# A change to a kernel

A Trainium2 kernel in raw Bass. Each change is traced through the code before it is run; then its result is given, and at the end why.

## The inputs

From the reference program:

~~~python
kernel_name = 'mk_adj_resnorm_d4_adj_r2_aa1e63'
~~~

The reference program's inputs, by name, type and shape:

~~~text
x: float32 [2048, 256]
adj: float32 [2048, 2048]
L0_gnn_W: float32 [8, 256, 32]
L0_gnn_b: float32 [8, 32]
L1_gnn_W: float32 [256, 1024]
L1_gnn_a: float32 [4, 512, 1]
L2_gnn_W1: float32 [512, 256]
L2_gnn_b1: float32 [256]
L2_gnn_W2: float32 [512, 256]
L2_gnn_b2: float32 [256]
L3_gnn_W: float32 [256, 256]
~~~

## The kernel

This version passes the check below. Parts that the changes do not touch are left out, as marked.

~~~python
import math
from contextlib import ExitStack
import concourse.bass as bass
from concourse import mybir
def graph_stack(nc, x_in, xt_in, adj_in, w0_in, b0_in, w1_in, a_in, w2a_in, b1_in, w2b_in, b2_in, w3_in, out):
    F32, F16, BF16 = mybir.dt.float32, mybir.dt.float16, mybir.dt.bfloat16
    ALU, ACT, AX = mybir.AluOpType, mybir.ActivationFunctionType, mybir.AxisListType
    P = 128
    N, D = x_in.shape
    T = N // P
    H, A2 = a_in.shape[0], a_in.shape[1]
    K2 = D // P
    R = 4
    CH = 2 * R * P
    BANKS = CH // P
    SLOTS = 4
    GROUPS = (N // CH) * H
    STEPS = GROUPS * T
    PW = D + 2
    WS = 64.0
    LCAP = 6 * math.log(2.0)
    SLOPE = 0.01
    EPS = 1e-5
    AHEAD = 3
    WARM = 36
    FRONT = 192
    POOL_LOWS = 6
    NL = 16
    LW = N // (NL // 2)
    JH = T // 2
    FIRST_LOADS = (0, 2, 1, 3)
    ctx = ExitStack()
    with ctx:
        def sb(name, shape, dt):
            return ctx.enter_context(nc.sbuf_tensor(name, shape, dt))
        def sem(name):
            return ctx.enter_context(nc.semaphore(name))
        adj = sb("adj", [P, T, N], BF16)
        x = sb("x", [P, T, D], F32)
        arena = sb("arena", [P, 2 * T * H * PW // 2], F32)
        w0 = sb("w0", [P, 2, K2, D], F16)
        w1 = sb("w1", [P, 2, K2, H * D], F16)
        w2a = sb("w2a", [P, 2, K2, 2 * D], F16)
        w2b = sb("w2b", [P, 2, K2, 2 * D], F16)
        w3 = sb("w3", [P, 2, K2, D], F16)
        rho = sb("rho", [P, 2, CH], F32)
        ring_a = sb("ring_a", [P, SLOTS, CH], F32)
        ring_hl = sb("ring_hl", [P, SLOTS, 2, CH], F16)
        ident = sb("ident", [P, P], F16)
        ident_f = sb("ident_f", [P, P], F32)
        head_of = sb("head_of", [P, H], F32)
        stat = sb("stat", [P, R, 6], F32)
        stat_end = sb("stat_end", [P, 2, 6], F32)
        mv = sb("mv", [P, R, 2], F32)
        veps = sb("veps", [P, R], F32)
        rstd = sb("rstd", [P, R], F32)
        epsv = sb("epsv", [P, 1], F32)
        capv = sb("capv", [P, 1], F32)
        y = sb("y", [P, BANKS, D], F32)
        dsel = sb("dsel", [P, H], F32)
        dcol = sb("dcol", [P, 1], F32)
        held = sb("held", [P, 1], F32)
        total = sb("total", [P, R, D], F32)
        b12 = w0[:, :, :, :].rearrange("p a k f -> p (a k f)").bitcast(F32).rearrange("p (a f) -> p a f", a=2)
        warm = y[:, 0, 0:P // 2].bitcast(F16)
        neghalf = sb("neghalf", [P, T], F32)
        deg = sb("deg", [P, T], F32)
        degp = sb("degp", [P, T], F32)
        dis = sb("dis", [P, T], F32)
        disw = sb("disw", [P, T], F32)
        dis2w = sb("dis2w", [P, T], F32)
        wa = sb("wa", [P, K2, 2, H], F32)
        was = sb("was", [P, 2, K2, 2, H], F16)
        sd = sb("sd", [P, 2, H, T], F32)
        dall = sd[:, 1, :, :].rearrange("p h t -> p t h")
        dmx = sb("dmx", [P, H], F32)
        dmb = sb("dmb", [P, H], F32)
        bias_g = sb("bias_g", [P, H], F32)
        bias_b = sb("bias_b", [P, H], F32)
        gam = sb("gam", [P, H, T], F32)
        shift = sb("shift", [P, H, T], F32)
        rden = sb("rden", [P, BANKS], F32)
        ps = ctx.enter_context(nc.psum_tensor("ps", [P, 8, 512], F32))
        s_dram = nc.dram_tensor("s_scratch", [H, N], F32, kind="Internal").ap()
        def part(base, words, dt, text, **kw):
            v = base[:, words[0]:words[1]]
            if dt is not F32:
                v = v.bitcast(dt)
            return v.rearrange(text, **kw) if text else v
        LOW, ROW = D, 2 * D + 8
        PSET = T * ROW // 2
        pset = [part(arena, (s * PSET, (s + 1) * PSET), F16, "p (t f) -> p t f", t=T) for s in range(2)]
        own = part(arena, (2 * PSET, 2 * PSET + T * D), F32, "p (t f) -> p t f", t=T)
        hid = part(arena, (2 * PSET + T * D, 2 * PSET + 2 * T * D), F32, "p (t f) -> p t f", t=T)
        STAGES = 4
        SW = JH * LW
        stage = part(arena, (PSET, PSET + STAGES * SW), F32, "p (s w) -> p s w", s=STAGES)
        w1f = part(arena, (PSET + STAGES * SW, PSET + STAGES * SW + K2 * H * D), F32, "p (k h f) -> p k h f", k=K2, h=H)
        o = PSET + STAGES * SW + K2 * H * D
        w1ff = w1f.rearrange("p k h f -> p k (h f)")
        xts = part(arena, (PSET + STAGES * SW, PSET + STAGES * SW + T * D), F32, "p (t c) -> p t c", t=T)
        abc = part(arena, (o, o + H * A2), F32, "p (h s f) -> p h s f", h=H, s=2)
        VW = T * H * PW // 2
        val = [part(arena, (s * VW, (s + 1) * VW), F16, "p (t h f) -> p t h f", t=T, h=H) for s in range(2)]
        a_flat = ring_a[:, :, :].rearrange("p a c -> p (a c)")
        bias0 = part(a_flat, (3 * CH, 3 * CH + D), F32, None)
        xs = part(a_flat, (0, R * D), F16, "p (s q f) -> p s q f", s=R, q=2)
        w0f = part(a_flat, (R * D, R * D + K2 * D), F32, "p (k f) -> p k f", k=K2)
        t_flat = total[:, :, :].rearrange("p r f -> p (r f)")
        w3f = part(t_flat, (0, K2 * D), F32, "p (k f) -> p k f", k=K2)
        r_flat = rho[:, :, :].rearrange("p a c -> p (a c)")
        w2f = part(t_flat, (0, 4 * D), F32, "p (s k f) -> p k s f", s=2, k=K2)
        SROWS = H * T
        srow = r_flat[0:SROWS, 0:P]
        prod = part(a_flat, (2 * CH, 2 * CH + H * D), F32, "p (h f) -> p h f", h=H)
        xg = part(y[:, :, :].rearrange("p a f -> p (a f)"), (0, BANKS * D), F16, "p (s q f) -> p s q f", s=BANKS, q=2)
        sd_bank = ps[:, 7, 0:2 * 2 * H * T].rearrange("p (t b c) -> p t b c", t=T, b=2)
        xt = ring_hl[:, :, :, :].rearrange("p a b c -> p (a b c)").rearrange("p (t c) -> p t c", t=T)
        ld_x = [sem(f"ld_x{i}") for i in range(R)]
        ld_xt = [sem(f"ld_xt{i}") for i in range(7)]
        ld_adj = [sem(f"ld_adj{i}") for i in range(STAGES)]
        ld_w0 = [sem(f"ld_w0{i}") for i in range(K2)]
        ld_w3, ld_w1, ld_w2a, ld_w2b, ld_a, ld_b, ld_b12 = (sem(n) for n in (
            "ld_w3", "ld_w1", "ld_w2a", "ld_w2b", "ld_a", "ld_b", "ld_b12"))
        s_cast, s_cast_act = sem("s_cast"), sem("s_cast_act")
        s_id0, s_id, s_one, s_nh = sem("s_id0"), sem("s_id"), sem("s_one"), sem("s_nh")
        s_wh, s_wl = sem("s_wh"), sem("s_wl")
        s_w0h, s_w0l = sem("s_w0h"), sem("s_w0l")
        s_wsc, s_wlh = sem("s_wsc"), sem("s_wlh")
        s_prod, s_wa, s_wah, s_was = sem("s_prod"), sem("s_wa"), sem("s_wah"), sem("s_was")
        s_xb = sem("s_xb")
        s_hi, s_lo = sem("s_hi"), sem("s_lo")
        s_warm = sem("s_warm")
        s_tc = [sem(f"s_tc{i}") for i in range(2)]
        s_accp, s_sump, s_vp = sem("s_accp"), sem("s_sump"), sem("s_vp")
        s_w, s_ph, s_c = sem("s_w"), sem("s_ph"), sem("s_c")
        s_acc, s_sum, s_half = sem("s_acc"), sem("s_sum"), sem("s_half")
        s_deg, s_degp, s_dis, s_disw = sem("s_deg"), sem("s_degp"), sem("s_dis"), sem("s_disw")
        s_u, s_v, s_h = sem("s_u"), sem("s_v"), sem("s_h")
        s_stat, s_aggr, s_ve, s_rstd, s_norm = (sem(n) for n in ("s_stat", "s_aggr", "s_ve", "s_rstd", "s_norm"))
        s_dmx, s_dmb, s_bias, s_shift, s_gam, s_ones = (sem(n) for n in (
            "s_dmx", "s_dmb", "s_bias", "s_shift", "s_gam", "s_ones"))
        s_ht, s_yh, s_yl = sem("s_ht"), sem("s_yh"), sem("s_yl")
        s_srow, s_sdl = sem("s_srow"), sem("s_sdl")
        s_idf, s_hs, s_turn, s_sr = sem("s_idf"), sem("s_hs"), sem("s_turn"), sem("s_sr")
        ld_rho = [sem(f"ld_rho{i}") for i in range(2)]
        s_dsel, s_dcol, s_cap, s_rx = sem("s_dsel"), sem("s_dcol"), sem("s_cap"), sem("s_rx")
        s_e, s_a, s_ah = sem("s_e"), sem("s_a"), sem("s_ah")
        s_al = sem("s_al")
        s_mm = sem("s_mm")
        s_z = sem("s_z")
        s_rd, s_ev, s_add = sem("s_rd"), sem("s_ev"), sem("s_add")
        s_out = sem("s_out")
        def tiles(eng, lo, hi, body):
            t = lo
            while t % R and t < hi:
                body(t, t % R)
                t += 1
            if hi - t > R:
                with eng.Fori(t // R, hi // R) as r:
                    for u in range(R):
                        body(r * R + u, u)
            else:
                for u in range(t, hi):
                    body(u, u % R)
        def groups(eng, body, after):
            body(0, 0, 0)
            with eng.Fori(0, H - 1) as c:
                body(c * 2 + 1, c, 1)
                body(c * 2 + 2, c + 1, 0)
            body(GROUPS - 1, H - 1, 1)
            after(GROUPS - 1)
        CHUNKS = [(0, 1), (1, 2), (2, 4), (4, 5), (5, 6)] + [(t, t + 2) for t in range(6, T, 2)]
        XT_LOADS = [(0, 1), (1, 2), (2, 4), (4, 6), (6, 8), (8, 12), (12, 16)]
        def xt_loaded(t):
            return ld_xt[next(n for n, (lo, hi) in enumerate(XT_LOADS) if lo <= t < hi)], 16
        def cast_done(n):
            if n < STAGES:
                return (s_cast_act if n % 2 else s_cast), n // 2 + 1
            return s_cast_act, n + 1 - STAGES // 2
        def cast_of(n):
            src = stage[:, n % STAGES, :].rearrange("p (j w) -> p j w", j=JH)
            return adj[:, (n % 2) * JH:(n % 2 + 1) * JH, (n // 2) * LW:(n // 2 + 1) * LW], src
        PLACES = {3: {5: [0], 6: [1, 2], 7: [3, 4], 8: [5, 6], **{t: [t - 2] for t in range(9, T)}},
                  4: {6: [0], 7: [1], 8: [2, 3], 9: [4], 10: [5], 11: [6, 7], 12: [8], 13: [9], 14: [10, 11], 15: [12]}}
        TAKES = {3: {5: [0], 6: [1, 2], 7: [3, 4], 8: [5, 6], **{t: [t - 2] for t in range(9, T)}},
                 4: {4: [0], 5: [1], 6: [2, 3], 7: [4], 9: [5], 10: [6, 7], 11: [8], 12: [9], 14: [10, 11], 15: [12]}}
        LEFT = {3: T - 2, 4: T - 3}
        TURN_OVER = T - 1
        WHOLE = (1, 3)
        def turned(k, t):
            return s_tc[t % 2], 16 * ((k - 1) * T // 2 + t // 2 + 1)
        def prep_bank(k, u):
            return ps[:, 4 + u, :]
        at = bass.ds
        w0r = w0_in.rearrange("(k p) h e -> p k (h e)", p=P)
        block = ctx.enter_context(nc.Block())
        @block.sync
        def _(sp):
            xr = x_in.rearrange("(t p) d -> p t d", p=P)
            for n, (lo, hi) in enumerate(XT_LOADS):
                if n != 1:
                    sp.dma_start(xts[:, lo:hi, :], xt_in[:, lo:hi, :]).then_inc(ld_xt[n], 16)
                if n == 0:
                    sp.dma_start(w0f[:, 1, :], w0r[:, 1, :]).then_inc(ld_w0[1], 16)
            adj_n = adj_in.rearrange("c h p w -> (c h) p w")
            def load_adj(n):
                if n >= STAGES:
                    sp.wait_ge(*cast_done(n - STAGES))
                sp.dma_start(stage[:, n % STAGES, :], adj_n[n]).then_inc(ld_adj[n % STAGES], 16)
            for n in FIRST_LOADS:
                load_adj(n)
            sp.dma_start(bias0, b0_in.rearrange("(a n) -> a n", a=1).partition_broadcast(P)).then_inc(ld_b, 16)
            def load_x(r):
                sp.dma_start(x[:, r * R:(r + 1) * R, :], xr[:, r * R:(r + 1) * R, :]).then_inc(ld_x[r], 16)
            load_x(0)
            load_adj(4)
            load_adj(5)
            load_x(1)
            load_adj(6)
            load_adj(7)
            sp.wait_ge(s_lo, T)
            sp.dma_start(w1f, w1_in.rearrange("(k p) (h f) -> p k h f", p=P, h=H)).then_inc(ld_w1, 16)
            sp.dma_start(abc.rearrange("p h s f -> p (h s f)"),
                         a_in.rearrange("h f a -> a (h f)").partition_broadcast(P)).then_inc(ld_a, 16)
            load_adj(8)
            load_adj(9)
            load_x(2)
            def turn(t):
                if t >= 2:
                    sp.wait_ge(*turned(1, t - 2))
                sp.wait_ge(s_lo, T + t + 1)
                sp.dma_start_transpose(xt[:, t, :].rearrange("p (c i) -> p c i", c=2 * K2),
                                       xg[:, t % BANKS, :, :].rearrange("p q f -> p (q f)")).then_inc(s_tc[t % 2], 16)
            for n in range(10, NL):
                load_adj(n)
                if n == 11:
                    load_x(3)
                turn(n - 10)
            for t in range(NL - 10, T):
                turn(t)
            sp.wait_ge(s_cap, 1)
            sp.dma_start(s_dram.rearrange("h (t p) -> (h t) p", p=P), srow).then_inc(s_srow, 16)
            sp.wait_ge(s_srow, 16)
            def load_rho(h, q):
                sp.dma_start(rho[:, q, :], s_dram[at(h, 1), q * CH:(q + 1) * CH].partition_broadcast(P))\
                  .then_inc(ld_rho[q], 16)
            load_rho(0, 0)
            load_rho(0, 1)
            sp.wait_ge(s_norm, T)
            sp.dma_start(part(t_flat, (0, 4 * D), F32, "p (c f) -> p c f", c=4),
                         w2a_in.rearrange("(c p) f -> p c f", p=P)).then_inc(ld_w2a, 16)
            sp.wait_ge(s_wl, 3)
            sp.dma_start(part(t_flat, (0, 4 * D), F32, "p (c f) -> p c f", c=4),
                         w2b_in.rearrange("(c p) f -> p c f", p=P)).then_inc(ld_w2b, 16)
            sp.wait_ge(s_wl, 4)
            sp.dma_start(w3f, w3_in.rearrange("(k p) f -> p k f", p=P)).then_inc(ld_w3, 16)
            with sp.Fori(1, H) as h:
                for q in range(2):
                    sp.wait_ge(s_a, h * (2 * T) + (q - 1) * T)
                    load_rho(h, q)
            for k in (2, 3, 4):
                if k > 2:
                    sp.wait_ge(s_w, k * T)
                for t in range(T):
                    if t >= 2:
                        sp.wait_ge(*turned(k, t - 2))
                    if k == 2 and t % R == 0:
                        if t // R < SLOTS - 1:
                            sp.wait_ge(s_mm, (GROUPS - 1) * (T - 1) + T - SLOTS + t // R + 1)
                        else:
                            sp.wait_ge(s_z, GROUPS * BANKS)
                    sp.wait_ge(s_lo, k * T + t + 1)
                    sp.dma_start_transpose(xt[:, t, :].rearrange("p (c i) -> p c i", c=2 * K2),
                                           xs[:, t % R, :, :].rearrange("p q f -> p (q f)")).then_inc(s_tc[t % 2], 16)
            def store(t, u):
                sp.wait_ge(s_norm, t + (3 * T + 1))
                sp.dma_start(out.rearrange("(t p) d -> t p d", p=P)[at(t, 1)].rearrange("a p d -> p (a d)"),
                             x[:, at(t, 1), :].rearrange("p a d -> p (a d)")).then_inc(s_out, 16)
            tiles(sp, 0, T, store)
            sp.wait_ge(s_out, 16 * T)
        LAST_BANKS = [*range(R, BANKS), *range(R)]
        prep_w = {0: w0, 2: w2a, 3: w2b, 4: w3}
        def tile_of(buf, t):
            return buf[:, at(t, 1), :].rearrange("p a f -> p (a f)")
        @block.scalar
        def _(act):
            act.dma_start(w0f[:, 0, :], w0r[:, 0, :]).then_inc(ld_w0[0], 16)
            act.dma_start(xts[:, 1:2, :], xt_in[:, 1:2, :]).then_inc(ld_xt[1], 16)
            def w0_hi(kk):
                act.wait_ge(ld_w0[kk], 16)
                nc.scalar.activation(w0[:, 0, kk, :], w0f[:, kk, :], ACT.Copy, scale=WS)\
                  .then_inc(s_wh if kk == K2 - 1 else s_w0h, 1)
            def split_hi(k, t, u, src, ready):
                ready(act)
                if k == 2 and t >= R:
                    act.wait_ge(*turned(2, t - R))
                nc.scalar.activation(xs[:, u, 0, :], tile_of(src, t), ACT.Copy).then_inc(s_hi, 1)
            def take_p(k, t, u):
                act.wait_ge(s_w, t + (k * T + 1))
                b = prep_bank(k, u)
                dst = pset[k % 2][:, at(t, 1), 0:D].rearrange("p a f -> p (a f)")
                src = b[:, D:2 * D] if k in (2, 3) else b[:, 0:D]
                if k == 4:
                    nc.scalar.activation(tile_of(own, t), src, ACT.Copy, scale=dis2w[:, at(t, 1)])
                nc.scalar.activation(dst, src, ACT.Copy, scale=disw[:, at(t, 1)] if k == 4 else 1 / WS)\
                  .then_inc(s_ph, 1)
            def joint(k, src, ready):
                for t in range(AHEAD, T + AHEAD + 1):
                    if t < T:
                        split_hi(k, t, t % R, src, lambda e: ready(e, t))
                    if t - AHEAD > 0:
                        take_p(k, t - AHEAD - 1, (t - AHEAD - 1) % R)
            def w1_hi(kk):
                act.wait_ge(ld_w1, 16)
                ins = nc.scalar.activation(w1[:, 0, kk, :], w1ff[:, kk, :], ACT.Copy, scale=WS)
                if kk == K2 - 1:
                    ins.then_inc(s_wh, 1)
            def turned_hi(lo, hi):
                act.wait_ge(*xt_loaded(lo))
                nc.scalar.activation(xt[:, lo:hi, 0:D], xts[:, lo:hi, :], ACT.Copy).then_inc(s_hi, hi - lo)
            turned_hi(*CHUNKS[0])
            w0_hi(0)
            w0_hi(1)
            turned_hi(*CHUNKS[1])
            turned_hi(*CHUNKS[2])
            turned_after = {0: CHUNKS[3:5], 1: CHUNKS[5:6], 2: CHUNKS[6:7], 3: CHUNKS[7:8]}
            for t in range(T):
                take_p(0, t, t % R)
                for chunk in turned_after.get(t, []):
                    turned_hi(*chunk)
            for n, bi in enumerate((b1_in, b2_in)):
                act.dma_start(b12[:, n, :], bi.rearrange("(a n) -> a n", a=1).partition_broadcast(P)).then_inc(ld_b12, 16)
            def cast_n(n):
                act.wait_ge(ld_adj[n % STAGES], (n // STAGES + 1) * 16)
                nc.scalar.activation(*cast_of(n), ACT.Copy).then_inc(s_cast_act, 1)
            def was_hi():
                act.wait_ge(s_wa, 4 * K2)
                nc.scalar.activation(was[:, 0], wa[:, :, :, :], ACT.Copy, scale=WS).then_inc(s_wah, 1)
            def gat_hi(t):
                act.wait_ge(s_norm, t + 1)
                if t >= BANKS:
                    act.wait_ge(*turned(1, t - BANKS))
                nc.scalar.activation(xg[:, t % BANKS, 0, :], x[:, t, :], ACT.Copy).then_inc(s_hi, 1)
            for n in (1, 3, 4, 5, 6, 7):
                cast_n(n)
            CAST = cast_n
            behind = {3: [(w1_hi, 0), (w1_hi, 1)], 11: [(was_hi,)]}
            for n in range(8, NL):
                behind.setdefault(n - 5, []).append((CAST, n))
            for t in range(T):
                gat_hi(t)
                for step, *n in behind.get(t, []):
                    step(*n)
            def rho_exp(h, q):
                act.wait_ge(ld_rho[q], (h + 1) * 16)
                nc.scalar.activation(rho[:, q, :], rho[:, q, :], ACT.Exp, scale=-(1 - SLOPE),
                                     bias=capv[:, :]).then_inc(s_rx, 1)
            def value_hi(t, u):
                for half in range(2):
                    held_back = isinstance(t, int) and t == R - 1 and half == 1
                    act.wait_ge(s_ht, t * 2 + (half + (4 if held_back else 1)))
                    nc.scalar.activation(
                        val[0][:, at(t, 1), 2 * half:2 * half + 2, 0:D].rearrange("p a h f -> p (a h) f"),
                        ps[:, 2 * u + half, :].rearrange("p (h f) -> p h f", h=2), ACT.Copy, scale=1 / WS)\
                      .then_inc(s_yh, 1)
            for t in range(R - 1):
                value_hi(t, t)
            act.wait_ge(s_turn, 1)
            nc.scalar.activation(srow, ps[0:SROWS, 7, 0:P], ACT.Copy).then_inc(s_sr, 1)
            tiles(act, R - 1, T - 2 * R, value_hi)
            act.wait_ge(s_bias, 2)
            for h in range(H):
                nc.scalar.activation(gam[:, h, :], dall[:, :, h], ACT.Exp, scale=1 - SLOPE, bias=bias_g[:, h:h + 1])\
                  .then_inc(s_gam, 1)
            rho_exp(0, 0)
            def exp_adj(p, h, q, jt):
                if not (isinstance(p, int) and p == 0 and jt < SLOTS):
                    act.wait_ge(s_al, p * T + (jt + 1 - SLOTS))
                act.wait_ge(s_shift, H)
                nc.scalar.activation(ring_a[:, jt % SLOTS, :], adj[:, jt, q * CH:(q + 1) * CH], ACT.Exp,
                                     bias=shift[:, at(h, 1), jt]).then_inc(s_e, 1)
            def att_hi(p, jt):
                act.wait_ge(s_a, p * T + (jt + 1))
                if jt > 3:
                    act.wait_ge(s_mm, p * (T - 1) + (jt - 3))
                elif isinstance(p, int) and p == 0:
                    act.wait_ge(s_ht, 2 * R * (jt + 1))
                elif jt == 3:
                    act.wait_ge(s_z, p * BANKS)
                else:
                    act.wait_ge(s_mm, p * (T - 1) + (jt - 2))
                nc.scalar.activation(ring_hl[:, jt % SLOTS, 0], ring_a[:, jt % SLOTS], ACT.Copy).then_inc(s_ah, 1)
            ahead = {T - 8: [(exp_adj, (0, 0, 0, 0)), (exp_adj, (0, 0, 0, 1))], T - 6: [(att_hi, (0, 0))],
                     T - 5: [(exp_adj, (0, 0, 0, 2))], T - 4: [(att_hi, (0, 1))], T - 3: [(exp_adj, (0, 0, 0, 3))],
                     T - 2: [(att_hi, (0, 2))]}
            for t in range(T - 2 * R, T):
                value_hi(t, t % R)
                for step, which in ahead.get(t, []):
                    step(*which)
            def scale_attention(p):
                for b in range(BANKS):
                    act.wait_ge(s_rd, p * BANKS + (b + 1))
                    nc.scalar.activation(y[:, b, :], ps[:, b, 0:D], ACT.Copy, scale=rden[:, b:b + 1]).then_inc(s_ev, 1)
            def group(p, h, q):
                first = isinstance(p, int) and p == 0
# ... lines 407 to 429 left out
        def _(pe):
            TERMS = [(0, 0), (0, 1), (1, 0)]
            def project(k, t, u):
                if k == 0 and isinstance(t, int) and t == 0:
                    pe.wait_ge(s_w0l, 1)
                if k > 0:
                    pe.wait_ge(*turned(k, t))
                else:
                    pe.wait_ge(s_lo, t + 1)
                if k == 2 and t < R:
                    pe.wait_ge(s_ev, BANKS * (GROUPS - 1) + 1 + t)
                elif k > 1 or (k == 0 and t >= R):
                    pe.wait_ge(s_c, t + (k * T + 1 - R))
                xtt = tile_of(xt, t)
                bank = prep_bank(k, u)
                def xpart(a, kk):
                    return xtt[:, (a * K2 + kk) * P:(a * K2 + kk + 1) * P]
                steps = [(a, b, kk) for kk in range(K2) for a, b in TERMS]
                if k == 1:
                    for a, kk in ((0, 0), (1, 0), (0, 1), (1, 1)):
# ... lines 450 to 453 left out
                    ins.then_inc(s_w, 1)
                    return
                w = prep_w[k]
                width = w.shape[3]
# ... lines 458 to 463 left out
            def agg_step(a, k, it, bank, j, done):
                width = D + 1 if a == 0 else D
                pp = pset[k % 2]
                lhs = adj[:, j, at(it * P, P)]
                if a in WHOLE:
                    ins = nc.tensor.matmul(ps[:, bank, :], lhs, pp[:, j, 0:2 * D], start=(j == 0), stop=(j == T - 1))
                else:
                    nc.tensor.matmul(ps[:, bank, 0:width], lhs, pp[:, j, LOW:LOW + width], start=(j == 0), stop=False)
                    ins = nc.tensor.matmul(ps[:, bank, 0:D], lhs, pp[:, j, 0:D], start=False, stop=(j == T - 1))
                if done:
                    ins.then_inc(s_acc, 1)
            def group0(a, k, js):
                if len(js) > 1 and (0 in js or (a in WHOLE and T - 1 in js)):
                    order = [(j, it) for it in range(R) for j in js]
                else:
                    order = [(j, it) for j in js for it in range(R)]
                for n, (j, it) in enumerate(order):
                    if n < len(js) or it == 0:
                        pe.wait_ge(s_c, k * T + j + 1)
                    if j == 0 and a > 0:
                        pe.wait_ge(s_sum, (a - 1) * T + T - R + it + 1)
                    agg_step(a, k, it, it, j, j == T - 1)
# ... lines 486 to 498 left out
            def last_tile():
                pe.wait_ge(s_sum, 4 * T - R)
                for b, lo, hi, done in ((R - 1, 0, FRONT, s_accp), (R, FRONT, D, s_acc)):
                    for j in range(T):
                        lhs = adj[:, j, (T - 1) * P:T * P]
                        for half, first in ((0, j == 0), (1, False)):
                            ins = nc.tensor.matmul(ps[:, b, lo:hi], lhs,
                                                   pset[0][:, j, LOW * half + lo:LOW * half + hi],
                                                   start=first, stop=(half == 1 and j == T - 1))
                    ins.then_inc(done, 1)
            def rest(a, knext, ready):
                k = (0, 2, 3, 4)[a]
                def one(t, u):
                    pe.wait_ge(s_sum, t + (a * T - R + 1))
                    for j in range(T):
                        if j % JH == 0:
                            ready(t, u, j // JH)
                        for n in PLACES[knext].get(t, []) if knext in PLACES and j == T - 2 else []:
                            project(knext, n, n % R)
                        agg_step(a, k, t, u, j, j == T - 1)
# ... lines 519 to 528 left out
            def tail(k, a):
                group0(a, k, range(0, 5))
                each = (T - 2 - 5) // (T - LEFT[k])
                for n, t in enumerate(range(LEFT[k], T)):
                    project(k, t, t % R)
                    group0(a, k, range(5 + each * n, 5 + each * (n + 1) if t < T - 1 else T - 2))
                group0(a, k, range(T - 2, T))
# ... lines 536 to 548 left out
            def cast_ready(t, u, half):
                pe.wait_ge(s_cast_act, t + (half + 1 - u % 2 - STAGES // 2))
            rest(0, None, cast_ready)
            def values_half(t, u, half):
                xtt = tile_of(xt, t)
                if not (isinstance(t, int) and t < R):
                    pe.wait_ge(s_yl, t * 2 + (half + 1 - 2 * R))
                steps = [(a, b, kk) for kk in range(K2) for a, b in TERMS]
                for n, (a, b, kk) in enumerate(steps):
                    ins = nc.tensor.matmul(ps[:, 2 * u + half, :], xtt[:, (a * K2 + kk) * P:(a * K2 + kk + 1) * P],
                                           w1[:, b, kk, half * 512:(half + 1) * 512],
                                           start=(n == 0), stop=(n == len(steps) - 1))
                ins.then_inc(s_ht, 1)
            def values(t, u):
                for half in range(2):
                    values_half(t, u, half)
# ... lines 565 to 616 left out
            def attention_read(j):
                if j == 0:
                    pe.wait_ge(s_ev, BANKS * GROUPS)
# ... lines 620 to 626 left out
        def _(dve):
            def cast_n(n):
                dve.wait_ge(ld_adj[n % STAGES], (n // STAGES + 1) * 16)
                nc.vector.tensor_copy(*cast_of(n)).then_inc(s_cast, 1)
            def split_lo(k, t, u, src):
                dve.wait_ge(s_hi, t + (k * T + 1))
                nc.vector.tensor_sub(xs[:, u, 1, :], tile_of(src, t), xs[:, u, 0, :]).then_inc(s_lo, 1)
            def take(k, t, u):
                b = prep_bank(k, u)
                dve.wait_ge(s_ph, t + ((k - (k > 1)) * T + 1))
                hi = pset[k % 2][:, at(t, 1), 0:D].rearrange("p a f -> p (a f)")
                lo = pset[k % 2][:, at(t, 1), LOW:LOW + D].rearrange("p a f -> p (a f)")
                ot = tile_of(own, t)
                if k in (2, 3):
                    nc.vector.scalar_tensor_tensor(ot, b[:, 0:D], 1 / WS, b12[:, k - 2, :],
                                                   op0=ALU.mult, op1=ALU.add)
                src = b[:, D:2 * D] if k in (2, 3) else b[:, 0:D]
                nc.vector.scalar_tensor_tensor(lo, src, disw[:, at(t, 1)] if k == 4 else 1 / WS, hi,
                                               op0=ALU.mult, op1=ALU.subtract).then_inc(s_c, 1)
            def hold(s, value):
                dve.wait_ge(s, value)
                nc.vector.memset(held[:, :], 0.0)
            def statistics(l, slot):
                nc.vector.bn_stats(stat[:, slot, :], x[:, l - T, :]).then_inc(s_stat, 1)
                hold(s_stat, l + 1)
                nc.vector.bn_aggr(mv[:, slot, :], stat[:, slot, :]).then_inc(s_aggr, 1)
            def normalise(l, slot, xt_, src):
                dve.wait_ge(s_rstd, l + 1)
                nc.vector.tensor_scalar(xt_, src, mv[:, slot, 0:1], rstd[:, slot:slot + 1],
                                        ALU.subtract, ALU.mult).then_inc(s_norm, 1)
            def stages(a, k, t, u):
# ... lines 658 to 679 left out
                def relu():
                    dve.wait_ge(s_sum, q + 1)
                    if a == 1:
                        nc.vector.tensor_scalar(ht_, ht_, 0.0, None, ALU.max).then_inc(s_h, 1)
                    elif a == 2:
                        nc.vector.scalar_tensor_tensor(ot, ot, 0.0, ht_, op0=ALU.max, op1=ALU.add).then_inc(s_u, 1)
                def residual():
                    if a == 2:
                        dve.wait_ge(s_u, t + 1)
                    else:
                        dve.wait_ge(s_sum, q + 1)
                    nc.vector.scalar_tensor_tensor(tot, ot, 0.0, xt_, op0=ALU.max, op1=ALU.add).then_inc(s_v, 1)
                def stats():
                    if a == 0:
                        dve.wait_ge(s_sum, q + 1)
                    else:
                        dve.wait_ge(s_v, l + 1)
                    nc.vector.bn_stats(stat[:, u, :], tot).then_inc(s_stat, 1)
                def aggregate_stats():
                    hold(s_stat, q + 1)
                    nc.vector.bn_aggr(mv[:, u, :], stat[:, u, :]).then_inc(s_aggr, 1)
# ... lines 701 to 708 left out
                def split():
                    if t < R:
                        dve.wait_ge(*turned(k - 1, t + T - R))
                    else:
                        dve.wait_ge(*turned(k, t - R))
                    if a == 1:
                        dve.wait_ge(s_h, t + 1)
                        nc.vector.tensor_scalar(xs[:, u, 0, :], ht_, 0.0, None, ALU.max).then_inc(s_hi, 1)
                    else:
                        nc.vector.tensor_scalar(xs[:, u, 0, :], tot, mv[:, u, 0:1], rstd[:, u:u + 1],
                                                ALU.subtract, ALU.mult).then_inc(s_hi, 1)
                if k in (3, 4):
                    late_.append(split)
                return out_, late_
            def first_sums(a, k):
                lines = [sum(stages(a, k, t, t), []) for t in range(R)]
# ... lines 725 to 756 left out
                def one(t, u):
                    early, late_ = stages(a, k, t, u)[0], stages(a, k, t - 1, (u - 1) % R)[1]
                    if isinstance(t, int) and t == R:
                        late_ = []
                    if isinstance(t, int) and t in fill:
                        late_ += fill[t]
                    for n in range(max(len(early), len(late_))):
                        for st in early[n:n + 1] + late_[n:n + 1]:
                            st()
# ... lines 766 to 793 left out
            def sum_products(n):
                dve.wait_ge(s_prod, n + 1)
                heads = slice(2 * (n % 2), 2 * (n % 2) + 2)
                nc.vector.reduce_sum(wa[:, n // 4, n // 2 % 2, heads], prod[:, heads], axis=AX.X).then_inc(s_wa, 1)
            def turned_lo(lo, hi):
                dve.wait_ge(s_hi, hi)
                nc.vector.tensor_sub(xt[:, lo:hi, D:2 * D], xts[:, lo:hi, :], xt[:, lo:hi, 0:D]).then_inc(s_lo, hi - lo)
            def turned_hi(lo, hi):
                dve.wait_ge(s_hi, lo)
                dve.wait_ge(*xt_loaded(lo))
                nc.vector.tensor_copy(xt[:, lo:hi, 0:D], xts[:, lo:hi, :]).then_inc(s_hi, hi - lo)
            turned_lo(*CHUNKS[0])
            for kk, hi_made, lo_made in ((0, s_w0h, s_w0l), (1, s_wh, s_wl)):
# ... lines 807 to 813 left out
            for t in range(T):
# ... lines 815 to 820 left out
                if t in turned_after:
                    turned_hi(*CHUNKS[turned_after[t]])
            def weight_lo(n, buf, src, halves=range(K2)):
                dve.wait_ge(s_wh, n + 1)
                for kk in halves:
                    ins = nc.vector.scalar_tensor_tensor(buf[:, 1, kk, :], src[:, kk], WS, buf[:, 0, kk, :],
                                                         op0=ALU.mult, op1=ALU.subtract)
                if kk == K2 - 1:
                    ins.then_inc(s_wl, 1)
            def was_lo():
                dve.wait_ge(s_wah, 1)
                nc.vector.scalar_tensor_tensor(was[:, 1], wa[:, :, :, :], WS, was[:, 0],
                                               op0=ALU.mult, op1=ALU.subtract).then_inc(s_was, 1)
            fill = {t: [lambda t=t: sum_products(t - R)] for t in range(R, R + 4 * K2)}
            fill[12] = [lambda: weight_lo(1, w1, w1ff, [0]), was_lo]
            fill[13] = [lambda: weight_lo(1, w1, w1ff, [1])]
# ... lines 837 to 841 left out
            def value_lo(t, u):
                for half in range(2):
                    dve.wait_ge(s_yh, t * 2 + (half + 1))
                    hi, lo = (val[s][:, at(t, 1), 2 * half:2 * half + 2, 0:D].rearrange("p a h f -> p (a h) f")
                              for s in range(2))
                    nc.vector.scalar_tensor_tensor(lo, ps[:, 2 * u + half, :].rearrange("p (h f) -> p h f", h=2),
                                                   1 / WS, hi, op0=ALU.mult, op1=ALU.subtract).then_inc(s_yl, 1)
# ... lines 849 to 878 left out
            def weights(p, h, q, jt):
                if jt == 0:
                    dve.wait_ge(s_rx, p + 1)
                dve.wait_ge(s_e, p * T + (jt + 1))
                a = ring_a[:, jt % SLOTS, :]
                nc.vector.scalar_tensor_tensor(a, rho[:, q, :], gam[:, at(h, 1), jt], a, op0=ALU.max, op1=ALU.mult)\
                  .then_inc(s_a, 1)
            def att_lo(p, jt):
                dve.wait_ge(s_ah, p * T + (jt + 1))
                nc.vector.tensor_sub(ring_hl[:, jt % SLOTS, 1], ring_a[:, jt % SLOTS], ring_hl[:, jt % SLOTS, 0])\
                  .then_inc(s_al, 1)
# ... lines 890 to 896 left out
            def invert_sums(p, banks):
                for b in banks:
                    dve.wait_ge(s_z, p * BANKS + (b + 1))
                    nc.vector.reciprocal(rden[:, b:b + 1], ps[:, b, D:D + 1]).then_inc(s_rd, 1)
# ... lines 901 to 913 left out
            def chunk_statistics(q, it):
                if it == 0:
                    dve.wait_ge(s_add, 32 * (GROUPS - 1))
                if it == BANKS:
                    dve.wait_ge(s_ev, BANKS * GROUPS)
                statistics(T + it, it % R)
            def chunk_normalise(it):
                normalise(T + it, it % R, x[:, it, :], x[:, it, :])
# ... lines 922 to 938 left out
            def end(p):
                att_lo(p, T - 1)
                chunk_normalise(BANKS - 2)
                chunk_statistics(0, BANKS - 1)
                take_attention(p, 1, LAST_BANKS)
            groups(dve, group, end)
            dve.wait_ge(ld_b12, 32)
            for t in range(T):
# ... lines 947 to 951 left out
                if t == 0:
                    dve.wait_ge(s_lo, 2 * T + POOL_LOWS)
                if t + POOL_LOWS < T:
                    split_lo(2, t + POOL_LOWS, (t + POOL_LOWS) % R, x)
            first_sums(1, 3)
            other_sums(1, 3)
            first_sums(2, 4)
            other_sums(2, 4)
            first_sums(3, None)
            other_sums(3, None)
        @block.gpsimd
        def _(pool):
            nc.gpsimd.memset(warm, 0.0).then_inc(s_warm, 1)
            nc.gpsimd.memset(ident[:, :], 0.0).then_inc(s_id0, 1)
            nc.gpsimd.memset(pset[0][:, :, 2 * D:2 * D + 1], 1.0).then_inc(s_one, 1)
            pool.wait_ge(s_id0, 1)
            nc.gpsimd.affine_select(out=ident[:, :], in_=ident[:, :], compare_op=ALU.not_equal, fill=1.0, base=0,
                                    pattern=[[-1, P]], channel_multiplier=1).then_inc(s_id, 1)
            nc.gpsimd.memset(neghalf[:, :], -0.5).then_inc(s_nh, 1)
            nc.gpsimd.memset(epsv[:, :], EPS).then_inc(s_nh, 1)
            nc.gpsimd.memset(capv[:, :], LCAP).then_inc(s_nh, 1)
            pool.wait_ge(s_id, 1)
            nc.gpsimd.tensor_copy(ident_f[:, :], ident[:, :]).then_inc(s_idf, 1)
            nc.gpsimd.memset(head_of[:, :], 1.0).then_inc(s_hs, 1)
            pool.wait_ge(s_hs, 1)
            nc.gpsimd.affine_select(out=head_of[:, :], in_=head_of[:, :], compare_op=ALU.is_ge, fill=0.0, base=0,
                                    pattern=[[-T, H]], channel_multiplier=1).then_inc(s_hs, 1)
            pool.wait_ge(s_hs, 2)
            nc.gpsimd.affine_select(out=head_of[:, :], in_=head_of[:, :], compare_op=ALU.is_ge, fill=0.0, base=T - 1,
                                    pattern=[[T, H]], channel_multiplier=-1).then_inc(s_hs, 1)
            pool.wait_ge(s_nh, 3)
            pool.wait_ge(s_lo, CHUNKS[5][0])
            for lo, hi in CHUNKS[5:]:
                pool.wait_ge(s_hi, hi)
                nc.gpsimd.tensor_sub(xt[:, lo:hi, D:2 * D], xts[:, lo:hi, :], xt[:, lo:hi, 0:D]).then_inc(s_lo, hi - lo)
            pool.wait_ge(ld_b, 16)
            def add_b0(t):
                pool.wait_ge(ld_x[t // R], 16)
                nc.gpsimd.tensor_tensor(x[:, t, :], x[:, t, :], bias0, ALU.add).then_inc(s_xb, 1)
            for t in range(2 * R):
                add_b0(t)
            def product(n):
                if n == 0:
                    pool.wait_ge(ld_w1, 16)
                    pool.wait_ge(ld_a, 16)
                heads = slice(2 * (n % 2), 2 * (n % 2) + 2)
                if n >= 2:
                    pool.wait_ge(s_wa, n - 1)
                nc.gpsimd.tensor_tensor(prod[:, heads], w1f[:, n // 4, heads], abc[:, heads, n // 2 % 2, :], ALU.mult)\
                  .then_inc(s_prod, 1)
            def inv_std(l, slot):
                pool.wait_ge(s_aggr, l + 1)
                nc.gpsimd.tensor_tensor(veps[:, slot:slot + 1], mv[:, slot, 1:2], epsv[:, :], ALU.add).then_inc(s_ve, 1)
                pool.wait_ge(s_ve, l + 1)
                nc.gpsimd.tensor_tensor(rstd[:, slot:slot + 1], veps[:, slot:slot + 1], neghalf[:, 0:1], ALU.pow)\
                  .then_inc(s_rstd, 1)
            def prep_lo(k, t, u, src):
                pool.wait_ge(s_hi, t + (k * T + 1))
                to = xg[:, t % BANKS] if k == 1 else xs[:, u]
                nc.gpsimd.tensor_sub(to[:, 1, :], tile_of(src, t), to[:, 0, :]).then_inc(s_lo, 1)
            for t in range(T + 2):
                if t < T:
                    inv_std(t, t % R)
                if t >= 2:
                    prep_lo(1, t - 2, (t - 2) % R, x)
                if 0 <= t - 3 < 4 * K2:
                    product(t - 3)
                if 2 * R <= t + 2 < T:
                    add_b0(t + 2)
            pool.wait_ge(s_dmx, 1)
            nc.gpsimd.partition_all_reduce(dmb[:, :], dmx[:, :], P, bass.bass_isa.ReduceOp.max).then_inc(s_dmb, 1)
            pool.wait_ge(s_deg, T)
            nc.gpsimd.tensor_scalar(degp[:, :], deg[:, :], 1.0, None, ALU.add).then_inc(s_degp, 1)
            pool.wait_ge(s_degp, 1)
            nc.gpsimd.tensor_tensor(dis[:, :], degp[:, :], neghalf[:, :], ALU.pow).then_inc(s_dis, 1)
            pool.wait_ge(s_dis, 1)
            nc.gpsimd.tensor_scalar(disw[:, :], dis[:, :], 1 / WS, None, ALU.mult).then_inc(s_disw, 1)
            pool.wait_ge(s_disw, 1)
            nc.gpsimd.tensor_tensor(dis2w[:, :], disw[:, :], dis[:, :], ALU.mult).then_inc(s_disw, 1)
            def later_weight(n, buf, src, loaded):
                pool.wait_ge(loaded, 16)
                nc.gpsimd.tensor_scalar(src, src, WS, None, ALU.mult).then_inc(s_wsc, 1)
                pool.wait_ge(s_wsc, n - 1)
                for kk in range(K2):
                    hi, lo = buf[:, 0, kk, :], buf[:, 1, kk, :]
                    if n < 4:
                        hi, lo = (v.rearrange("p (s f) -> p s f", s=2) for v in (hi, lo))
                    nc.gpsimd.tensor_copy(hi, src[:, kk]).then_inc(s_wlh, 1)
                    pool.wait_ge(s_wlh, (n - 2) * K2 + kk + 1)
                    ins = nc.gpsimd.tensor_sub(lo, src[:, kk], hi)
                ins.then_inc(s_wl, 1)
            later_weight(2, w2a, w2f, ld_w2a)
            later_weight(3, w2b, w2f, ld_w2b)
            later_weight(4, w3, w3f, ld_w3)
            for p in range(GROUPS - 1):
                for half in range(2):
                    pool.wait_ge(s_ev, p * BANKS + (half + 1) * R)
                    first = (p % 2) * BANKS + half * R
                    nc.gpsimd.dma_start(x[:, first:first + R, :], y[:, half * R:(half + 1) * R, :], accum_op=ALU.add)\
                      .then_inc(s_add, 16)
            for t in range(T, T + BANKS - 1):
                inv_std(t, t % R)
            for t in range(POOL_LOWS):
                if t == R - 1:
                    inv_std(T + BANKS - 1, R - 1)
                prep_lo(2, t, t % R, x)
            tiles(pool, T + BANKS, 2 * T, inv_std)
            tiles(pool, 0, T, lambda t, u: prep_lo(3, t, u, hid))
            def norm_and_last_lo(t, u):
                inv_std(t + 2 * T, u)
                prep_lo(4, t, u, x)
            tiles(pool, 0, T, norm_and_last_lo)
            tiles(pool, 3 * T, 4 * T, inv_std)
_ORDER = ["x", "adj", "L0_gnn_W", "L0_gnn_b", "L1_gnn_W", "L1_gnn_a", "L2_gnn_W1", "L2_gnn_b1", "L2_gnn_W2",
          "L2_gnn_b2", "L3_gnn_W"]
def kernel(**inputs):
    import numpy as np
    import concourse.bacc as bacc
# ... lines 1070 to 1082 left out
    for k in (_ORDER[0], "x_turned", *_ORDER[1:]):
        a = np.ascontiguousarray(host[k])
        arrays[f"in_{k}"] = a
        args.append(nc.dram_tensor(f"in_{k}", a.shape, _mybir.dt.from_np(a.dtype), kind="ExternalInput").ap())
    args.append(nc.dram_tensor("out_x", host["x"].shape, _mybir.dt.float32, kind="ExternalOutput").ap())
    graph_stack(nc, *args)
    r = run_bass_kernel_spmd(nc, [arrays], core_ids=[0])
    return r.results[0]["out_x"]
~~~

## The check

Each version is built for the chip and then run in the instruction-level simulator with its race detector on. The run must end, and the outputs must be finite and agree with the reference within bounds. A version can fail by a data race, a semaphore race, a deadlock, NaN or inf, wrong values, a read of memory that it has not written, or a refusal by the build. The simulator fills memory that was never written with NaN and refuses most reads of bytes that still belong to an earlier tile.

## Change 1, to the kernel above

~~~diff
--- before.py
+++ after.py
@@ -23,6 +23,7 @@
     EPS = 1e-5
     AHEAD = 3
     WARM = 36
+    TURNS = 4
     FRONT = 192
     POOL_LOWS = 6
     NL = 16
@@ -113,11 +114,12 @@
         SROWS = H * T
         srow = r_flat[0:SROWS, 0:P]
         prod = part(a_flat, (2 * CH, 2 * CH + H * D), F32, "p (h f) -> p h f", h=H)
-        xg = part(y[:, :, :].rearrange("p a f -> p (a f)"), (0, BANKS * D), F16, "p (s q f) -> p s q f", s=BANKS, q=2)
+        xg = [part(v, (0, BANKS * D), F16, "p (s q f) -> p s q f", s=BANKS, q=2)
+              for v in (y[:, :, :].rearrange("p a f -> p (a f)"), r_flat)]
         sd_bank = ps[:, 7, 0:2 * 2 * H * T].rearrange("p (t b c) -> p t b c", t=T, b=2)
         xt = ring_hl[:, :, :, :].rearrange("p a b c -> p (a b c)").rearrange("p (t c) -> p t c", t=T)
         ld_x = [sem(f"ld_x{i}") for i in range(R)]
-        ld_xt = [sem(f"ld_xt{i}") for i in range(7)]
+        ld_xt = [sem(f"ld_xt{i}") for i in range(6)]
         ld_adj = [sem(f"ld_adj{i}") for i in range(STAGES)]
         ld_w0 = [sem(f"ld_w0{i}") for i in range(K2)]
         ld_w3, ld_w1, ld_w2a, ld_w2b, ld_a, ld_b, ld_b12 = (sem(n) for n in (
@@ -131,7 +133,7 @@
         s_xb = sem("s_xb")
         s_hi, s_lo = sem("s_hi"), sem("s_lo")
         s_warm = sem("s_warm")
-        s_tc = [sem(f"s_tc{i}") for i in range(2)]
+        s_tc = [sem(f"s_tc{i}") for i in range(TURNS)]
         s_accp, s_sump, s_vp = sem("s_accp"), sem("s_sump"), sem("s_vp")
         s_w, s_ph, s_c = sem("s_w"), sem("s_ph"), sem("s_c")
         s_acc, s_sum, s_half = sem("s_acc"), sem("s_sum"), sem("s_half")
@@ -171,7 +173,7 @@
             body(GROUPS - 1, H - 1, 1)
             after(GROUPS - 1)
         CHUNKS = [(0, 1), (1, 2), (2, 4), (4, 5), (5, 6)] + [(t, t + 2) for t in range(6, T, 2)]
-        XT_LOADS = [(0, 1), (1, 2), (2, 4), (4, 6), (6, 8), (8, 12), (12, 16)]
+        XT_LOADS = [(0, 1), (1, 2), (2, 4), (4, 8), (8, 12), (12, 16)]
         def xt_loaded(t):
             return ld_xt[next(n for n, (lo, hi) in enumerate(XT_LOADS) if lo <= t < hi)], 16
         def cast_done(n):
@@ -189,7 +191,7 @@
         TURN_OVER = T - 1
         WHOLE = (1, 3)
         def turned(k, t):
-            return s_tc[t % 2], 16 * ((k - 1) * T // 2 + t // 2 + 1)
+            return s_tc[t % TURNS], 16 * (((k - 1) * T + t) // TURNS + 1)
         def prep_bank(k, u):
             return ps[:, 4 + u, :]
         at = bass.ds
@@ -199,6 +201,8 @@
         def _(sp):
             xr = x_in.rearrange("(t p) d -> p t d", p=P)
             for n, (lo, hi) in enumerate(XT_LOADS):
+                if n == 4:
+                    sp.wait_ge(*xt_loaded(2))
                 if n != 1:
                     sp.dma_start(xts[:, lo:hi, :], xt_in[:, lo:hi, :]).then_inc(ld_xt[n], 16)
                 if n == 0:
@@ -208,6 +212,7 @@
                 if n >= STAGES:
                     sp.wait_ge(*cast_done(n - STAGES))
                 sp.dma_start(stage[:, n % STAGES, :], adj_n[n]).then_inc(ld_adj[n % STAGES], 16)
+            sp.wait_ge(*xt_loaded(4))
             for n in FIRST_LOADS:
                 load_adj(n)
             sp.dma_start(bias0, b0_in.rearrange("(a n) -> a n", a=1).partition_broadcast(P)).then_inc(ld_b, 16)
@@ -226,19 +231,17 @@
             load_adj(8)
             load_adj(9)
             load_x(2)
-            def turn(t):
-                if t >= 2:
-                    sp.wait_ge(*turned(1, t - 2))
-                sp.wait_ge(s_lo, T + t + 1)
-                sp.dma_start_transpose(xt[:, t, :].rearrange("p (c i) -> p c i", c=2 * K2),
-                                       xg[:, t % BANKS, :, :].rearrange("p q f -> p (q f)")).then_inc(s_tc[t % 2], 16)
             for n in range(10, NL):
                 load_adj(n)
                 if n == 11:
                     load_x(3)
-                turn(n - 10)
-            for t in range(NL - 10, T):
-                turn(t)
+            for t in range(T):
+                if t >= TURNS:
+                    sp.wait_ge(*turned(1, t - TURNS))
+                sp.wait_ge(s_lo, T + t + 1)
+                sp.dma_start_transpose(xt[:, t, :].rearrange("p (c i) -> p c i", c=2 * K2),
+                                       xg[t // BANKS][:, t % BANKS, :, :].rearrange("p q f -> p (q f)"))\
+                  .then_inc(s_tc[t % TURNS], 16)
             sp.wait_ge(s_cap, 1)
             sp.dma_start(s_dram.rearrange("h (t p) -> (h t) p", p=P), srow).then_inc(s_srow, 16)
             sp.wait_ge(s_srow, 16)
@@ -263,8 +266,8 @@
                 if k > 2:
                     sp.wait_ge(s_w, k * T)
                 for t in range(T):
-                    if t >= 2:
-                        sp.wait_ge(*turned(k, t - 2))
+                    if t >= TURNS:
+                        sp.wait_ge(*turned(k, t - TURNS))
                     if k == 2 and t % R == 0:
                         if t // R < SLOTS - 1:
                             sp.wait_ge(s_mm, (GROUPS - 1) * (T - 1) + T - SLOTS + t // R + 1)
@@ -272,7 +275,8 @@
                             sp.wait_ge(s_z, GROUPS * BANKS)
                     sp.wait_ge(s_lo, k * T + t + 1)
                     sp.dma_start_transpose(xt[:, t, :].rearrange("p (c i) -> p c i", c=2 * K2),
-                                           xs[:, t % R, :, :].rearrange("p q f -> p (q f)")).then_inc(s_tc[t % 2], 16)
+                                           xs[:, t % R, :, :].rearrange("p q f -> p (q f)"))\
+                      .then_inc(s_tc[t % TURNS], 16)
             def store(t, u):
                 sp.wait_ge(s_norm, t + (3 * T + 1))
                 sp.dma_start(out.rearrange("(t p) d -> t p d", p=P)[at(t, 1)].rearrange("a p d -> p (a d)"),
@@ -339,9 +343,7 @@
                 nc.scalar.activation(was[:, 0], wa[:, :, :, :], ACT.Copy, scale=WS).then_inc(s_wah, 1)
             def gat_hi(t):
                 act.wait_ge(s_norm, t + 1)
-                if t >= BANKS:
-                    act.wait_ge(*turned(1, t - BANKS))
-                nc.scalar.activation(xg[:, t % BANKS, 0, :], x[:, t, :], ACT.Copy).then_inc(s_hi, 1)
+                nc.scalar.activation(xg[t // BANKS][:, t % BANKS, 0, :], x[:, t, :], ACT.Copy).then_inc(s_hi, 1)
             for n in (1, 3, 4, 5, 6, 7):
                 cast_n(n)
             CAST = cast_n
@@ -1007,13 +1009,14 @@
                   .then_inc(s_rstd, 1)
             def prep_lo(k, t, u, src):
                 pool.wait_ge(s_hi, t + (k * T + 1))
-                to = xg[:, t % BANKS] if k == 1 else xs[:, u]
+                to = xg[t // BANKS][:, t % BANKS] if k == 1 else xs[:, u]
                 nc.gpsimd.tensor_sub(to[:, 1, :], tile_of(src, t), to[:, 0, :]).then_inc(s_lo, 1)
-            for t in range(T + 2):
+            for t in range(T + 1):
                 if t < T:
                     inv_std(t, t % R)
-                if t >= 2:
-                    prep_lo(1, t - 2, (t - 2) % R, x)
+                for n in (t - 2,) if t < 9 else (7, 8) if t == 9 else (t - 1,):
+                    if n >= 0:
+                        prep_lo(1, n, n % R, x)
                 if 0 <= t - 3 < 4 * K2:
                     product(t - 3)
                 if 2 * R <= t + 2 < T:
~~~

### Trace

1. The diff in order.
 - `TURNS = 4` is new. `xg` becomes a list: `xg[0]` on `y`, `xg[1]` on `r_flat`, the bytes of `rho`.
 - `ld_xt` shrinks to 6 semaphores and `s_tc` grows to 4. `XT_LOADS` merges (4,6) and (6,8) into (4,8). `turned` gets a new formula.
 - SP waits for `ld_xt[2]` before load 4 and for `ld_xt[3]` before the adjacency loads.
 - The k=1 transposes leave the `load_adj` loop, wait on tile t-4 and read `xg[t // BANKS]`. The k=2..4 transposes also wait on t-4.
 - `gat_hi` loses its `turned(1, t - BANKS)` wait.
 - On Pool, `prep_lo(1, n)` runs on a new schedule, in `range(T + 1)`.

2. Sizes. `w1` halves of 512 columns give H*D = 1024. `SROWS = H * T` must fit in 128 rows, and N = 2*CH = 2048 fits the 16 tiles of `XT_LOADS`. So T = 16, D = 256, H = 4, GROUPS = 8. `rho` holds 2*1024 = 2048 words per partition. `xg[1]` takes BANKS*D = 2048 words, an exact fit. Slot s covers words 256s to 256s+255. No SBUF is added, and one semaphore is added net.

3. `XT_LOADS` indices. `xt_loaded(2)` gives `ld_xt[2]`, `xt_loaded(4)` and `xt_loaded(6)` give `ld_xt[3]`, `xt_loaded(8)` gives `ld_xt[4]`, `xt_loaded(12)` gives `ld_xt[5]`. SP issues 0, 2, 3, waits for 2, then issues 4 and 5, and then waits for 3. Each load waited on is already issued and depends on no engine. Load 1 still comes from ACT. Each semaphore has one DMA and a wait at 16, the full count that the Trainium skill's DMA engine page requires.

4. `turned` values. For k=1: t=0 gives sem 0 at 16, t=7 gives sem 3 at 32, t=15 gives sem 3 at 64. For k=2: t=0 gives sem 0 at 16*(16//4+1) = 80. For k=4, t=15: 16*(63//4+1) = 256. Each pass adds 4 DMAs, or 64, per semaphore, so the counts agree.
 Can two transposes in flight share a semaphore? Within a pass, t is issued only after t-4 reached its full count, and t-4 is its predecessor on that semaphore. Across passes, k=3 and k=4 start after `s_w >= k * T`, whose projections waited on every `turned(k-1, t)`. Between k=1 and k=2 lies the attention: `value_hi` waits `s_ht`, and the values read the `xt` tiles that `project(1, t)` waited for. Each predecessor has landed.

5. Four transposes in flight. All are issued from SP, which is one descriptor stream. The hazard in the Trainium skill concerns two transposing streams, and ACT's DMAs are plain copies. Sources and destinations of four consecutive tiles are disjoint: `xs[:, t % 4]` has four slots.

6. Reuse of `xs`. Did the old wait on t-2 protect a slot? `split_hi` for k=2 waits `turned(2, t - R)`. The DVE `split` waits `turned(k, t - R)`, and for t < 4 `turned(k - 1, t + 12)`. These are same-slot predecessors under the new formula too: t=5 waits for tile 1. The low-half writers wait for the matching `s_hi`, so they follow.

7. `gat_hi` without its wait. Tile 8 now writes `xg[1]` slot 0 rather than slot 0 of `y`, so tiles 0..15 use 16 distinct slots. Is anything live in `rho` then? Its printed uses are `srow`, `load_rho`, `rho_exp` and `weights`, all later. `prep_lo` writes the low half of the same slot, and SP waits `s_lo >= T + t + 1` before reading it.

8. The later writes over `xg[1]`. ACT writes `srow`, words 0..127 of 64 partitions, which is inside tile 8's source. It does so after `s_turn >= 1`. The turned matrix has H*T = 64 rows, scores of all 16 tiles, and each comes from a `project(1, t)` that begins with `pe.wait_ge(*turned(k, t))`. The exact line that increments `s_turn` is left out, but a matrix of all tiles' scores cannot exist before those waits.
 `load_rho` then overwrites both halves. Could transposes 12..15, which read `rho[:, 1]`, still be reading? SP itself has only waited through tile 11. It also waits `s_cap` and then `s_srow`, whose DMA reads the completed `srow`. That chain passes through PE's waits on tiles 12..15. The question closes with the data dependency.
 For `xg[0]`, the next overwrite of `y` is `scale_attention`, after `s_rd`, after attention matmuls on PE behind those same waits.

9. Transposes moved behind all adjacency loads. Could SP block? `load_adj(15)` waits `cast_done(11)`, that is `s_cast_act >= 10`. ACT makes cast 11 after `gat_hi(6)`, which needs `s_norm >= 7`. Layer 0 for tile 6 needs its sums and casts; `rest(0, None, ...)` places no k=1 projection. Tile 6's sums wait for `s_cast_act` at most 6+2-0-2 = 6, cast 7, one of the casts before the `gat_hi` loop. ACT no longer waits for any transpose in this loop, so a cycle through SP is absent. `load_x(3)` comes at n=11, earlier in the same queue.

10. Pool schedule. t=2 gives n=0; t=8 gives 6; t=9 gives 7 and 8; t=10 gives 9; t=16 gives 15. Every n appears once, in order, so `s_lo` thresholds keep their meaning. At t=16 `inv_std` is skipped.

11. Could the earlier low parts deadlock Pool? Iteration 10 does `inv_std(10)`, then waits `s_hi >= 26` for `gat_hi(9)`, which needs `s_norm >= 10`. Normalising tile 9 needs `s_rstd >= 10`, given in iteration 9, and belongs to the late stages of DVE's `one(10)`.
 What does `one(10)` need from Pool? `sum_products(6)` needs `product(6)`, iteration 9. The bias for tile 10 came in iteration 8.
 Iteration 9 waits for `gat_hi(8)`, hence `one(9)`, needing `product(5)` from iteration 8. `one(11)` needs `product(7)` from iteration 10, behind only `one(10)`.
 `was_hi` sits after `gat_hi(11)` and needs `s_wa >= 8` from `one(11)`, so `gat_hi(12)` is reachable. `add_b0(15)` in iteration 13 follows `prep_lo(1, 12)`, needing normalisation in `one(13)`, while tile 15 comes later.
 Iteration 15 needs normalised tile 14, whose `s_rstd` was given in iteration 14. The end of `other_sums` is not printed; Pool has already posted `inv_std(15)` before the wait for tile 15.

12. Overwriting `xt` in k=1. Tile t is written after `s_lo >= T + t + 1`, behind `s_norm >= t + 1`, behind layer-0 aggregation over all j, so projection 0 has read it. In k=2 the `s_mm` and `s_z` waits at t % 4 == 0 stand, and one ring slot is four `xt` tiles.

13. Weighing. The riskiest access is `load_rho(0, 1)` over `rho[:, 1]`, which transposes 12..15 read. It closes through `sp.wait_ge(s_cap, 1)` and `sp.wait_ge(s_srow, 16)` behind PE's `pe.wait_ge(*turned(k, t))`. The Pool reordering is next, and its dependencies run backwards in time only. No fault was found in the printed lines, so a pass is expected.

Verdict before the run: it passes the check (chance of passing: 86 in 100).

### Result

The version passed the check. It also gave the right result on a Trainium2 chip.

## Why change 1 passed

A near version failed with a data race:

~~~text
RaceCondition: Serialization hazard (transpose DMA then transpose DMA): the earlier instruction completes at semaphore $143 >= 32 and engine Activation has only waited for $143 >= 0 when the current instruction issues; two descriptor streams (different issuing engines or SWDGE queues) may have crossbar transposes in flight at the same time. On trn2 both complete with status ok while whole source rows can land in the wrong columns of both destinations. Make that engine wait for the value the earlier instruction completes at, its full completion count: a smaller count, or waiting only until the earlier instruction has issued, is not enough.
Earlier instruction:
[cut]
~~~

From that version to this one:

~~~diff
--- before.py
+++ after.py
@@ -236,5 +236,5 @@
                 if n == 11:
                     load_x(3)
-            for t in (*range(0, T, 2), T - 1):
+            for t in range(T):
                 if t >= TURNS:
                     sp.wait_ge(*turned(1, t - TURNS))
@@ -345,16 +345,8 @@
                 act.wait_ge(s_norm, t + 1)
                 nc.scalar.activation(xg[t // BANKS][:, t % BANKS, 0, :], x[:, t, :], ACT.Copy).then_inc(s_hi, 1)
-            def turn(t):
-                if t >= TURNS:
-                    act.wait_ge(*turned(1, t - TURNS))
-                act.wait_ge(s_lo, T + t + 1)
-                act.dma_start_transpose(xt[:, t, :].rearrange("p (c i) -> p c i", c=2 * K2),
-                                        xg[t // BANKS][:, t % BANKS, :, :].rearrange("p q f -> p (q f)"))\
-                   .then_inc(s_tc[t % TURNS], 16)
             for n in (1, 3, 4, 5, 6, 7):
                 cast_n(n)
             CAST = cast_n
-            behind = {3: [(w1_hi, 0), (w1_hi, 1)], 11: [(was_hi,), (turn, 1), (turn, 3)], 12: [(turn, 5), (turn, 7)],
-                      13: [(turn, 9), (turn, 11)], 14: [(turn, 13)]}
+            behind = {3: [(w1_hi, 0), (w1_hi, 1)], 11: [(was_hi,)]}
             for n in range(8, NL):
                 behind.setdefault(n - 5, []).append((CAST, n))
~~~

The easiest place to break is the layer-1 run of crossbar transposes, now up to four in flight. The loop `for t in range(T):` on SP keeps it right: it issues all 16 `sp.dma_start_transpose` calls, so there is one transposing stream. ACT's own DMAs are plain `dma_start` copies.

The near version kept the even tiles and tile 15 on SP and issued tiles 1, 3, ..., 13 from ACT through `act.dma_start_transpose`. ACT's waits were `turned(1, t - TURNS)`, which for odd tiles names only the odd-tile semaphores, and `s_lo`, which says the source is ready. Neither covers SP's transposes. The message says Activation had waited only for `$143 >= 0` against a completion at 32. The earlier one is likely SP's tile 4 or 6, the second DMA on its semaphore. The rule, stated by the message and by the Trainium skill's DMA engine page, is that the later stream must wait for the earlier stream's full completion count.

With a single stream, `turned(1, t - TURNS)` keeps each semaphore to one transpose in flight. The two `xg` halves give 16 source slots, so the wait removed from `gat_hi` is not needed. SP's later `load_rho` overwrites tiles 8 to 15's sources, behind `sp.wait_ge(s_cap, 1)`.

The trace in hindsight. The forecast was right. Step 5 decided it: all transposes come from SP, one stream, and ACT's DMAs are plain copies. The near version's message confirms that this is the rule the checker applies. Step 13 ranked `load_rho(0, 1)` as the riskiest access, while the run shown broke on stream exclusivity; that is a matter of ranking.



Step 8 rested on unprinted lines for `s_turn` and `s_cap`, and step 11 on partly printed `stages` and `other_sums`. The pass settles those doubts for the simulator: no race on `rho`, no deadlock from the new Pool order. The chip run separately gave the right result.

To carry over. When more crossbar transposes are put in flight or moved between queues, check which engine issues each one: one issuing stream needs only its slot and semaphore waits, while a second needs a wait for the first stream's full completion count.
